# A change to a kernel

A Trainium2 kernel in raw Bass. Each change is traced through the code before it is run; then its result is given, and at the end why.

## The inputs

From the reference program:

~~~python
kernel_name = 'mk_flamingo_gated_d2_seqx_r8_b63ef2'
~~~

The reference program's inputs, by name, type and shape:

~~~text
x: float32 [8, 256, 256]
ctx_2048: float32 [8, 64, 256]
g_xattn: float32 [2]
g_ffn: float32 [2]
L0_xattn_Wq: float32 [256, 256]
L0_xattn_Wg: float32 [256, 256]
L0_xattn_bg: float32 [256]
L0_xattn_Wkv: float32 [512, 256]
L0_xattn_Wo: float32 [256, 256]
L0_ffn_router_w: float32 [8, 256]
L0_ffn_w_gate: float32 [8, 256, 176]
L0_ffn_w_up: float32 [8, 256, 176]
L0_ffn_w_down: float32 [8, 176, 256]
L0_ffn_sw_gate: float32 [256, 704]
L0_ffn_sw_up: float32 [256, 704]
L0_ffn_sw_down: float32 [704, 256]
L0_ffn_shared_gate_w: float32 [256]
L1_xattn_Wq: float32 [256, 256]
L1_xattn_bq: float32 [256]
L1_xattn_Wkv: float32 [256, 512]
L1_xattn_bkv: float32 [512]
L1_xattn_Wp: float32 [256, 256]
L1_xattn_bp: float32 [256]
L1_ffn_router_w: float32 [16, 256]
L1_ffn_gate_w: float32 [16, 176, 256]
L1_ffn_up_w: float32 [16, 176, 256]
L1_ffn_down_w: float32 [16, 256, 176]
L1_ffn_shared_gate_w: float32 [704, 256]
L1_ffn_shared_up_w: float32 [704, 256]
L1_ffn_shared_down_w: float32 [256, 704]
L1_ffn_se_gate_w: float32 [1, 256]
~~~

## The kernel

This version passes the check below. Parts that the changes do not touch are left out, as marked.

~~~python
from contextlib import ExitStack
import concourse.bass as bass
from concourse import mybir
F32 = mybir.dt.float32
F16 = mybir.dt.float16
I32 = mybir.dt.int32
U32 = mybir.dt.uint32
ACT = mybir.ActivationFunctionType
ALU = mybir.AluOpType
AX = mybir.AxisListType.X
P = 128
D = 256
C = D // P
HEADS, HD = 16, 16
MAGIC = 1.5 * 2.0 ** 23
SW = 256.0
# ... lines 17 to 22 left out
        self.sem, self.start = sem, start
def gated_flamingo(nc, a, out, stage=99):
    T = a["x"].shape[0]
    NT = T // P
# ... lines 27 to 31 left out
    EI = a["dn0"].shape[1]
    EG = 2 * EI
    EC = EI // 2
    SI = a["sdn0"].shape[0]
    SG = 2 * SI
    SCH = SG // P
    SFULL = SI // P
# ... lines 39 to 45 stand in the diff
        def sb(name, shape, dt=F32):
            return ctx.enter_context(nc.sbuf_tensor("sb_" + name, shape, dt))
        def sem(name):
            return ctx.enter_context(nc.semaphore(name))
        PS = ctx.enter_context(nc.psum_tensor("PS", [P, 8, 512], F32))
        x_sb = sb("x_sb", [P, NT, D])
        idf = sb("idf", [P, P])
# ... lines 53 to 65 left out
        EXP_COLS = 16 * (2 * C * EG + 2 * 2 * D)
        region = sb("region", [P, EXP_COLS], F16)
        reg32 = region[:, :].bitcast(F32)
        half = EXP_COLS // 2
        GU = (region[:, half:half + 8 * 4 * EG // 1].rearrange("p (e h c n) -> p e h c n", e=8, h=2, c=C),
              region[:, 0:16 * 4 * EG].rearrange("p (e h c n) -> p e h c n", e=16, h=2, c=C))
        DN = (region[0:EC, half + 8 * 4 * EG:EXP_COLS].rearrange("p (e h c n) -> p e h c n", e=8, h=2, c=2),
              region[0:EC, 16 * 4 * EG:EXP_COLS].rearrange("p (e h c n) -> p e h c n", e=16, h=2, c=2))
        sgu = sb("sgu", [P, 2, C, SG], F16)
        sdn = sb("sdn", [P, 2, SFULL + 1, D], F16)
        stg = sb("stg", [P, 4, 2 * EG])
        xnT = sb("xnT", [P, 2, C, T], F16)
# ... lines 78 to 97 left out
        wk1 = sb("wk1", [P, 4, 512])
        wkh = sb("wkh", [P, 8, 512], F16)
        w0_as_f32 = wa0[:, :, :, :].rearrange("p h c n -> p (h c n)").bitcast(F32)
        xg = w0_as_f32.rearrange("p (r d) -> p r d", d=D)
# ... lines 102 to 110 left out
        slotu = sb("slotu", [P, 4, NT], U32)
        wsel = sb("wsel", [P, 4, NT])
        sgate = sb("sgate", [P, NT])
        texp = sb("texp", [1, max(NS)], I32)
        texpf = sb("texpf", [1, max(NS)])
        phase = sem("phase")
# ... lines 117 to 123 left out
        shared_ready = [sem(f"shared_ready{l}") for l in range(2)]
        experts_ready = [sem(f"experts_ready{l}") for l in range(2)]
        shared_used = sem("shared_used"); experts_used = sem("experts_used")
# ... lines 127 to 130 left out
        def steps(eng, total, unroll, lead, tail, fn):
            rounds = (total - lead - tail) // unroll
            for s in range(lead):
                fn(0, s)
            with eng.Fori(0, rounds) as i:
                for s in range(unroll):
                    fn(i * unroll, lead + s)
            for s in range(lead + rounds * unroll, total):
                fn(0, s)
        def at_least(eng, s, base, n):
            if isinstance(base, int) and base + n <= 0:
                return
            assert isinstance(base, int) or n > 0, "a wait on a register's value has to be positive"
            if isinstance(s, Count):
                s, n = s.sem, n + s.start
            if isinstance(base, int):
                if base + n > 0:
                    eng.wait_ge(s, base + n)
            else:
                eng.wait_ge(s, base + n)
        def meet(eng, n):
            eng.drain().then_inc(phase, 1)
            eng.wait_ge(phase, 3 * n)
        w0f, w1f, ctxf = reg32[:, 0:2560], reg32[:, 2560:4608], reg32[:, 4608:5632]
        rwf = [reg32[:, 5632:5632 + C * 9], reg32[:, 5664:5664 + C * 17]]
        def inside(base, s, lo, hi):
            return not isinstance(base, int) or lo <= base + s < hi
# ... lines 158 to 169 left out
        def stats(t):
            xt = x_sb[:, t, :] if isinstance(t, int) else x_sb[:, t, :].rearrange("p o d -> p (o d)")
            m = mv[:, t, :] if isinstance(t, int) else mv[:, t, :].rearrange("p o d -> p (o d)")
            nc.vector.bn_stats(bst[:, :], xt)
            nc.vector.drain()
            nc.vector.bn_aggr(mv1[:, :], bst[:, :])
            nc.vector.drain()
            nc.vector.tensor_copy(m, mv1[:, :])
        def stats_end(n):
            nc.vector.drain()
            nc.vector.tensor_scalar(ve[:, :], mv[:, :, 1], LN_EPS, None, ALU.add).then_inc(stats_ready, 1)
        def mm3(out_, lhs, rhs, more=False, begun=False):
            for c in range(C):
                for n, (i, j) in enumerate(HL):
                    last = nc.tensor.matmul(out_, lhs(i, c), rhs(j, c), start=(c == 0 and n == 0 and not begun),
                                            stop=(c == C - 1 and n == 2 and not more))
            return last
        KSH = SFULL + 1
        BLK = T // 512
        def both(name, *first):
            s = sem(name)
            return Count(s, 0), Count(s, first[0])
# ... lines 192 to 198 left out
        r_exp = both("r_exp", 1)
        r_sel = both("r_sel", 1)
        r_count = both("r_count", 1)
        r_slots = both("r_slots", 1)
        s_gu = both("s_gu", BLK * KSH)
        s_silu = both("s_silu", BLK * KSH)
        s_h = both("s_h", BLK * KSH)
        s_hh = both("s_hh", BLK * KSH)
# ... lines 207 to 227 stand in the diff
            for t in range(NT + 1):
                if t < NT:
                    at_least(pe, r_xn[l], 0, t + 1)
                    if t >= 2:
                        at_least(pe, r_xl[l], 0, t - 1)
                    for c in range(C):
                        last = nc.tensor.transpose(PS[:, t % 2, c * P:(c + 1) * P], xnf[:, t, c * P:(c + 1) * P], idf[:, :])
                    last.then_inc(r_xT[l].sem, 1)
                if t >= 1:
# ... lines 237 to 240 left out
                    mm3(PS[:, 2 + (t - 1) % 2, 0:n], lambda i, c: xnT[:, i, c, (t - 1) * P:t * P],
                        lambda j, c: rw[l][:, j, c, :]).then_inc(r_lg[l].sem, 1)
            at_least(pe, r_sel[l], 0, 1)
            cnt = PS[:, 0, 0:(NT + 1) * E[l]]
            nc.tensor.matmul(cnt, tri[:, :], selm[:, :, 0:E[l]], start=True, stop=False, skip_group_check=True)
            for t in range(NT):
                last = nc.tensor.matmul(PS[:, 0, (t + 1) * E[l]:(NT + 1) * E[l]], ones_h[:, :],
# ... lines 248 to 254 stand in the diff
                nc.scalar.activation(xnT[:, 0, :, t * P:(t + 1) * P],
                                     PS[:, t % 2, 0:D].rearrange("p (c n) -> p c n", c=C), ACT.Copy).then_inc(r_xh[l].sem, 1)
# ... lines 257 to 263 stand in the diff
            for t in range(NT + 2):
                if t < NT:
                    nc.vector.tensor_scalar(xnf[:, t, :], x_sb[:, t, :], mv[:, t, 0:1], rstd[:, t:t + 1],
                                            ALU.subtract, ALU.mult).then_inc(r_xn[l].sem, 1)
                if 1 <= t <= NT:
                    at_least(dve, r_xh[l], 0, t)
                    s = slice((t - 1) * P, t * P)
                    nc.vector.tensor_tensor(xnT[:, 1, :, s], PS[:, (t - 1) % 2, 0:D].rearrange("p (c n) -> p c n", c=C),
                                            xnT[:, 0, :, s], ALU.subtract).then_inc(r_xl[l].sem, 1)
# ... lines 273 to 280 left out
            nc.vector.tensor_tensor(ex[:, :, 0:n], L, bc(sm[:, 0, :], n), ALU.subtract).then_inc(r_shift[l].sem, 1)
# ... lines 282 to 335 left out
            for k in range(k_):
                nc.vector.scalar_tensor_tensor(hot, R, float(k), slotv[:, :, 0:n], ALU.is_equal, ALU.mult)
                dve.drain()
                nc.vector.tensor_reduce(slotk[:, k, :], hot, AX, ALU.add)
                dve.drain()
            nc.vector.tensor_copy(slotu[:, 0:k_, :], slotk[:, 0:k_, :])
            w = wk1[:, :, :].rearrange("p a b -> p (a b)")[0:1, 0:NS[l] * n].rearrange("p (j e) -> p j e", e=n)
            nc.vector.tensor_tensor(w, bc(tileno[:, 0:NS[l]], n), sm[0:1, 5:6, 0:n].broadcast_to([1, NS[l], n]), ALU.is_ge)
            dve.drain()
            nc.vector.tensor_reduce(texpf[:, 0:NS[l]], w, AX, ALU.add)
# ... lines 346 to 367 stand in the diff
            for t in range(NT):
                for k in range(TOPK[l]):
# ... lines 370 to 561 stand in the diff
        q_int = sem("q_int"); q_T = sem("q_T"); q_ready = sem("q_ready")
        h_qk = sem("h_qk"); h_max = sem("h_max"); h_exp = sem("h_exp"); h_int = sem("h_int"); h_pT = sem("h_pT")
        h_pc = sem("h_pc"); h_pv = sem("h_pv")
# ... lines 565 to 622 left out
        def quantise(dve, x_, y_, s_, r_, n, scale=1.0):
# ... lines 624 to 635 left out
        def attn1_keys_dve(dve):
# ... lines 637 to 652 left out
            for t in range(KT):
# ... lines 654 to 664 left out
                kk = wkh[:, 4 + t, :].rearrange("p (h i d) -> p h i d", i=2, d=HD)
                nc.vector.tensor_copy(kk[:, :, 0, :], k3)
                dve.drain()
                nc.vector.tensor_tensor(kk[:, :, 1, :], k3, kk[:, :, 0, :], ALU.subtract).then_inc(p_kq, 1)
        def row_of(base, s, ap):
            if isinstance(base, int):
                return ap[:, base + s]
            v = ap[:, bass.ds(base + s, 1)]
# ... lines 673 to 679 stand in the diff
                for c in range(C):
                    last = nc.tensor.transpose(PS[:, 7, c * P:(c + 1) * P], q_row[:, c * P:(c + 1) * P], idf[:, :])
                last.then_inc(q_xT, 1)
            def query_products(tb, ts):
                at_least(pe, q_xl, tb, ts + 1)
                mm3(PS[:, 7, 0:D], lambda i, c: q_hl[:, i, c * P:(c + 1) * P],
# ... lines 686 to 738 left out
            def step(base, s):
# ... lines 740 to 753 left out
                if inside(base, ts, 1, NT + 1):
# ... lines 755 to 757 left out
                        project(base, ts - 1)
            queries(0, 0)
            query_products(0, 0)
# ... lines 761 to 767 stand in the diff
            n = (NT - 3) // 2
            with eng.Fori(0, n) as i:
                for s in range(2 * PAIRS, 4 * PAIRS):
                    step(i * 2, s)
            for s in range(2 * PAIRS, (NT - 2 * n + 1) * PAIRS + 1):
# ... lines 773 to 779 stand in the diff
                nc.scalar.activation(q_hl[:, 0, :], PS[:, 7, 0:D], ACT.Copy).then_inc(q_xh, 1)
            def query_copies(tb, ts):
                at_least(act, q_T, tb, ts + 1)
                nc.scalar.activation(q_iT[ts % 2].rearrange("p g n -> p (g n)"), PS[:, 7, :].bitcast(F16)[:, 0:2 * D],
                                     ACT.Copy).then_inc(q_ready, 1)
            def exponentials(base, s):
# ... lines 786 to 789 left out
                for h in range(2):
                    head = 2 * pair + h
                    last = nc.scalar.activation(h_e[u][:, h, :], PS[:, 2 * u + h, :], ACT.Exp, bias=h_nb[u][:, h:h + 1],
                                                scale=q_s[v][:, head:head + 1], accum_out=o_sum[v][:, head:head + 1])
                last.then_inc(h_exp, 1)
            def copies(base, s):
# ... lines 796 to 798 left out
                nc.scalar.activation(h_T[u].rearrange("p a b -> p (a b)"), PS[:, 4 + u, :].bitcast(F16),
                                     ACT.Copy).then_inc(h_pc, 1)
            def output_high(tb, ts):
                at_least(act, o_T, tb, ts + 1)
                at_least(act, o_y, tb, ts)
                for c in range(C):
                    last = nc.scalar.activation(o_hl[:, 0, c * P:(c + 1) * P], PS[:, 7, c * P:(c + 1) * P], ACT.Copy,
                                                scale=sv[:, c:c + 1])
                last.then_inc(o_hi, 1)
            def step(base, s):
# ... lines 809 to 813 left out
                if inside(base, ts, 0, NT - 1):
# ... lines 815 to 817 left out
                        query_copies(base, ts + 1)
                if inside(base, ts, 1, NT + 1) and pair == 6:
                    output_high(base, ts - 1)
# ... lines 821 to 830 stand in the diff
                nc.vector.tensor_scalar(q_row, row_of(tb, ts, x_sb), row_of(tb, ts, mv)[:, 0:1],
                                        row_of(tb, ts, rstd)[:, 0:1] if not isinstance(tb, int) else rstd[:, tb + ts:tb + ts + 1],
                                        ALU.subtract, ALU.mult).then_inc(q_xn, 1)
            def queries_low(tb, ts):
                at_least(dve, q_xh, tb, ts + 1)
                at_least(dve, q_ps, tb, ts)
                nc.vector.tensor_tensor(q_hl[:, 1, :], PS[:, 7, 0:D], q_hl[:, 0, :], ALU.subtract).then_inc(q_xl, 1)
            def query_integers(tb, ts):
# ... lines 839 to 846 left out
                nc.vector.tensor_scalar(q_i.rearrange("p (h i d) -> p h i d", i=2, d=HD),
                                        q_t.rearrange("p (h d) -> p h d", d=HD).unsqueeze(2).broadcast_to([P, HEADS, 2, HD]),
                                        MAGIC, -MAGIC, ALU.add, ALU.add).then_inc(q_int, 1)
# ... lines 850 to 860 left out
            def integers(base, s):
# ... lines 862 to 864 left out
                nc.vector.tensor_scalar(h_p[u], h_e[u], MAGIC, -MAGIC, ALU.add, ALU.add).then_inc(h_int, 1)
# ... lines 866 to 882 left out
            def update(tb, ts):
                at_least(dve, o_y, tb, ts + 1)
                xt = row_of(tb, ts, x_sb)
                nc.vector.scalar_tensor_tensor(xt, PS[:, 7, 0:D], tgw[:, 1:2], xt, ALU.mult, ALU.add)
                dve.drain()
                nc.vector.tensor_tensor(xt, xt, bp[:, :], ALU.add).then_inc(o_x, 1)
# ... lines 889 to 913 left out
                        query_integers(base, ts + 1)
            queries(0, 0)
            queries_low(0, 0)
# ... lines 917 to 923 stand in the diff
                         a["ctxT"].rearrange("(c p) n -> p c n", c=C)).then_inc(ld_ctx, 16)
            sp.dma_start(w0f.rearrange("p (c n) -> p c n", c=C),
                         a["wa0"].rearrange("(c p) n -> p c n", c=C)).then_inc(ld_w0, 16)
            sp.dma_start(x_sb[:, :, :], a["x"].rearrange("(t p) d -> p t d", p=P)).then_inc(ld_x, 16)
            sp.dma_start(g4[:, 0:2], a["g_xattn"].rearrange("(o n) -> o n", o=1).broadcast_to([P, 2])).then_inc(ld_small, 16)
            sp.dma_start(g4[:, 2:4], a["g_ffn"].rearrange("(o n) -> o n", o=1).broadcast_to([P, 2])).then_inc(ld_small, 16)
            for dst, name in ((bq, "bq"), (bk, "bk"), (bp, "bp")):
                sp.dma_start(dst[:, :], a[name].rearrange("(o n) -> o n", o=1).broadcast_to([P, D])).then_inc(ld_small, 16)
            sp.dma_start(bv[:, :], a["bvT"]).then_inc(ld_small, 16)
            sp.dma_start(bg[:, :], a["bgT"]).then_inc(ld_small, 16)
# ... lines 934 to 938 left out
            if stage >= 3:
                sp.wait_ge(const_ready, 1)
                for l in range(2):
                    v = xs[l].rearrange("(p r) d -> p r d", p=P)
                    sp.dma_start(v, zero[:, :].unsqueeze(1).broadcast_to([P, NS[l], D])).then_inc(zeroed[l], 16)
# ... lines 944 to 947 left out
            def load_layer(l, r0):
# ... lines 949 to 956 left out
                def two_experts(base, s):
                    for k in range(2):
                        e = base * 2 + 2 * s + k if isinstance(base, int) else bass.ds(base * 2 + (2 * s + k), 1)
                        ge = a[f"gu{l}"][e] if isinstance(base, int) else a[f"gu{l}"][e, :, :].rearrange("o h n -> (o h) n")
                        de = a[f"dn{l}"][e] if isinstance(base, int) else a[f"dn{l}"][e, :, :].rearrange("o h n -> (o h) n")
                        load(2 * k, (base, r0 + 2 + s), ge.rearrange("(c p) n -> p c n", c=C), 2 * EG)
                        load(2 * k + 1, (base, r0 + 2 + s), de.rearrange("(c p) n -> p c n", c=2), 2 * D, EC)
                steps(sp, E[l] // 2, 1, 0, 0, two_experts)
            if stage >= 3:
                load_layer(0, 0)
                ffn_dma(sp, 0)
            if stage >= 6:
# ... lines 969 to 979 stand in the diff
            pl.wait_ge(stg_loaded[slot], seen)
            w = stg[0:rows, slot, 0:cols]
            s = swb[0:rows, 0:1].broadcast_to([rows, cols])
            nc.gpsimd.tensor_tensor(hi, w, s, ALU.mult)
            nc.gpsimd.tensor_tensor(w, w, s, ALU.mult)
            pl.drain()
            return nc.gpsimd.tensor_tensor(lo, w, hi, ALU.subtract).then_inc(stg_split[slot], 1)
        def split_layer(pl, l, r0):
            if l == 1:
                pl.wait_ge(shared_used, 1)
# ... lines 990 to 997 left out
            pl.drain().then_inc(shared_ready[l], 1)
            if l == 1:
                pl.wait_ge(experts_used, 1)
# ... lines 1001 to 1006 left out
            pl.drain().then_inc(experts_ready[l], 1)
        @block.gpsimd
        def _(pl):
# ... lines 1010 to 1018 left out
            pl.drain()
# ... lines 1020 to 1029 left out
            pl.drain()
# ... lines 1031 to 1033 left out
            pl.drain().then_inc(const_ready, 1)
            for n in range(1 if stage < 2 else 2 if stage < 4 else 3 if stage < 5 else 4):
# ... lines 1036 to 1041 left out
                pl.wait_ge(stats_ready, n + 1)
# ... lines 1043 to 1048 left out
        def _(act):
            act.wait_ge(ld_ctx, 16)
            nc.scalar.activation(ctxT[:, 0].rearrange("p c n -> p (c n)"), ctxf, ACT.Copy).then_inc(hi_done, 1)
            act.wait_ge(ld_w0, 16)
            nc.scalar.activation(wa0[:, 0].rearrange("p c n -> p (c n)"), w0f, ACT.Copy, scale=SW).then_inc(hi_done, 1)
            act.wait_ge(ld_w1, 16)
            nc.scalar.activation(wa1[:, 0].rearrange("p c n -> p (c n)"), w1f, ACT.Copy, scale=SW).then_inc(hi_done, 1)
            act.wait_ge(ld_rw, 32)
            for l in range(2):
                nc.scalar.activation(rw[l][:, 0].rearrange("p c n -> p (c n)"), rwf[l], ACT.Copy, scale=SW).then_inc(hi_done, 1)
            act.wait_ge(ld_small, 112)
            nc.scalar.activation(tg[:, :], g4[:, :], ACT.Tanh).then_inc(tg_ready, 1)
            for t in range(KT):
# ... lines 1062 to 1067 left out
                nc.scalar.activation(wkh[:, 2 * u, 0:D], PS[:, u, D:2 * D], ACT.Copy, scale=1 / SW).then_inc(kv_parts, 1)
                act.wait_ge(kv_k, t + 1)
                nc.scalar.activation(wkh[:, 2 * u + 1, 0:D], wk1[:, 2 * u + 1, 0:D], ACT.Copy).then_inc(kv_kh, 1)
                for b in (2 * t, 2 * t + 1):
                    act.wait_ge(sum_f, b + 1)
                    nc.scalar.activation(KV[:, 0, b].rearrange("p m k e -> p (m k e)"), la_t[b % 2],
                                         ACT.Copy).then_inc(sum_hi, 1)
            meet(act, 1)
            if stage >= 1:
                def batch(base, s):
                    u = s % 2
                    if inside(base, s, 0, NB):
                        at_least(act, a_xT, base, s + 1)
                        nc.scalar.activation(la_xh, PS[:, 0, :], ACT.Copy).then_inc(a_xh, 1)
# ... lines 1082 to 1092 left out
                        nc.scalar.activation(la_ph, la_phi, ACT.Copy).then_inc(a_phih, 1)
                    if inside(base, s, 1, NB + 1):
# ... lines 1095 to 1099 left out
                        nc.scalar.activation(la_oh, la_og, ACT.Copy).then_inc(a_ogh, 1)
# ... lines 1101 to 1113 left out
        def _(dve):
            nc.vector.memset(z_eps[:, :], Z_EPS)
            dve.wait_ge(hi_done, 1)
            nc.vector.tensor_tensor(ctxT[:, 1].rearrange("p c n -> p (c n)"), ctxf,
                                    ctxT[:, 0].rearrange("p c n -> p (c n)"), ALU.subtract).then_inc(lo_done, 1)
# ... lines 1119 to 1130 left out
            for t in range(KT):
                u = t % 2
                dve.wait_ge(kv_parts, t + 1)
                nc.vector.scalar_tensor_tensor(wk1[:, 2 * u + 1, 0:D], wk1[:, 2 * u, 0:D], 1.0, wk1[:, 2 * u, D:2 * D],
                                               ALU.min, ALU.add).then_inc(kv_k, 1)
# ... lines 1136 to 1154 left out
            if stage >= 1:
                dve.wait_ge(rstd_ready, 1)
                def normalise(base, s):
                    at_least(dve, a_xT, base, s - 1)
                    for i in range(2):
                        row = 2 * (s % 2) + i
                        if isinstance(base, int):
                            t = 2 * (base + s) + i
                            xt, m, r = x_sb[:, t, :], mv[:, t, 0:1], rstd[:, t:t + 1]
                        else:
                            t = bass.ds(base * 2 + (2 * s + i), 1)
                            xt, m, r = x_sb[:, t, :].rearrange("p o d -> p (o d)"), mv[:, t, 0], rstd[:, t]
                        last = nc.vector.tensor_scalar(xnf[:, row, :], xt, m, r, ALU.subtract, ALU.mult)
                    last.then_inc(a_xn, 1)
                def batch(base, s):
# ... lines 1170 to 1181 left out
                    if inside(base, s, 1, NB + 1):
# ... lines 1183 to 1195 left out
                        for i in range(2):
                            t = 2 * b + i if b is not None else bass.ds(base * 2 + (2 * (s - 1) + i), 1)
                            xt = x_sb[:, t, :] if b is not None else x_sb[:, t, :].rearrange("p o d -> p (o d)")
# ... lines 1199 to 1348 left out
~~~

## The check

Each version is built for the chip and then run in the instruction-level simulator with its race detector on. The run must end, and the outputs must be finite and agree with the reference within bounds. A version can fail by a data race, a semaphore race, a deadlock, NaN or inf, wrong values, a read of memory that it has not written, or a refusal by the build. The simulator fills memory that was never written with NaN and refuses most reads of bytes that still belong to an earlier tile.

## Change 1, to the kernel above

~~~diff
--- before.py
+++ after.py
@@ -39,7 +39,8 @@
     SREM = SI - SFULL * P
     E = (a["gu0"].shape[0], a["gu1"].shape[0])
     TOPK = (2, 4)
-    NS = tuple((T * TOPK[l] + E[l] * (P - 1)) // P for l in range(2))
+    NG = tuple(((T * TOPK[l] + E[l] * (P - 1)) // P + 1) // 2 for l in range(2))
+    NS = tuple(2 * n for n in NG)
     xs = [nc.dram_tensor(f"expert_in_{l}", [NS[l] * P, D], F32, kind="Internal").ap() for l in range(2)]
     ys = [nc.dram_tensor(f"expert_out_{l}", [NS[l] * P, D], F32, kind="Internal").ap() for l in range(2)]
     with ExitStack() as ctx:
@@ -207,21 +208,22 @@
         s_hl = both("s_hl", BLK * KSH)
         s_d = both("s_d", BLK * KSH)
         s_accr = both("s_accr", BLK)
-        e_xT = both("e_xT", NS[0])
-        e_xh = both("e_xh", NS[0])
-        e_xl = both("e_xl", NS[0])
-        e_gu = both("e_gu", NS[0])
-        e_silu = both("e_silu", NS[0])
-        e_h = both("e_h", NS[0])
-        e_hT = both("e_hT", NS[0])
-        e_hh = both("e_hh", NS[0])
-        e_hl = both("e_hl", NS[0])
-        e_d = both("e_d", NS[0])
-        e_y = both("e_y", NS[0])
-        e_ld = list(zip(*(both(f"e_ld{u}", 16 * ((NS[0] + 1 - u) // 2)) for u in range(2))))
-        e_st = list(zip(*(both(f"e_st{u}", 16 * ((NS[0] + 1 - u) // 2)) for u in range(2))))
-        c_ld = list(zip(*(both(f"c_ld{r}", 16 * len(range(r, NT * TOPK[0], 6))) for r in range(6))))
-        c_used = both("c_used", NT * TOPK[0])
+        e_xT = both("e_xT", NG[0])
+        e_xh = both("e_xh", NG[0])
+        e_xl = both("e_xl", NG[0])
+        e_gu = both("e_gu", NG[0])
+        e_silu = both("e_silu", NG[0])
+        e_h = both("e_h", NG[0])
+        e_hT = both("e_hT", NG[0])
+        e_hh = both("e_hh", NG[0])
+        e_hl = both("e_hl", NG[0])
+        e_d = both("e_d", NG[0])
+        e_y = both("e_y", NG[0])
+        e_ld = list(zip(*(both(f"e_ld{u}", 16 * (NG[0] // 2)) for u in range(2))))
+        e_st = list(zip(*(both(f"e_st{u}", 16 * (NG[0] // 2)) for u in range(2))))
+        RING = (4, 2)
+        c_ld = list(zip(*(both(f"c_ld{r}", 16 * TOPK[0] * NT // RING[0]) for r in range(RING[0]))))
+        c_used = both("c_used", NT)
         scattered = both("scattered", 16 * NT * TOPK[0])
         def route_pe(pe, l):
             n = E[l] + 1
@@ -248,7 +250,7 @@
                                         selm[:, t:t + 1, 0:E[l]].broadcast_to([P, NT - t, E[l]]),
                                         start=False, stop=(t == NT - 1), skip_group_check=True)
             last.then_inc(r_count[l].sem, 1)
-            meet(pe, 3 + 5 * l)
+            meet(pe, 3 + 4 * l)
         def route_act(act, l):
             for t in range(NT):
                 at_least(act, r_xT[l], 0, t + 1)
@@ -257,7 +259,7 @@
             at_least(act, r_shift[l], 0, 1)
             nc.scalar.activation(ex[:, :, 0:E[l]], ex[:, :, 0:E[l]], ACT.Exp)
             nc.scalar.activation(sm[:, 1, :], lg[:, :, E[l]], ACT.Exp, scale=-1.0).then_inc(r_exp[l].sem, 1)
-            meet(act, 3 + 5 * l)
+            meet(act, 3 + 4 * l)
         def route_dve(dve, l):
             n, k_ = E[l], TOPK[l]
             dve.wait_ge(rstd_ready, 2 + 2 * l)
@@ -346,22 +348,23 @@
             dve.drain()
             nc.vector.tensor_scalar(texp[:, 0:NS[l]], texpf[:, 0:NS[l]], float(n - 1), None, ALU.min)
             dve.drain().then_inc(r_slots[l].sem, 1)
-            meet(dve, 3 + 5 * l)
-        def tile_rows(ap, base, s):
-            v = ap.rearrange("(t p) d -> t p d", p=P)
+            meet(dve, 3 + 4 * l)
+        def group_rows(ap, base, s):
+            v = ap.rearrange("(g n p) d -> g p n d", p=P, n=2)
             return v[base + s] if isinstance(base, int) else \
-                v[bass.ds(base + s, 1), :, :].rearrange("o p d -> (o p) d")
+                v[bass.ds(base + s, 1), :, :, :].rearrange("o p n d -> (o p) n d")
         def ffn_dma(sp, l):
             at_least(sp, scattered[l], 0, 16 * NT * TOPK[l])
-            def slot_tile(base, s):
+            def group(base, s):
                 u = s % 2
-                if inside(base, s, 0, NS[l]):
+                if inside(base, s, 0, NG[l]):
                     at_least(sp, e_xT[l], base, s - 1)
-                    sp.dma_start(xg[:, u, :], tile_rows(xs[l], base, s)).then_inc(e_ld[l][u].sem, 16)
-                if inside(base, s, 2, NS[l] + 2):
-                    at_least(sp, e_y[l], base, s - 1)
-                    sp.dma_start(tile_rows(ys[l], base, s - 2), xg[:, 2 + u, :]).then_inc(e_st[l][u].sem, 16)
-            steps(sp, NS[l] + 2, 2, 2, 2, slot_tile)
+                    sp.dma_start(xg[:, 2 * u:2 * u + 2, :], group_rows(xs[l], base, s)).then_inc(e_ld[l][u].sem, 16)
+                if inside(base, s, 4, NG[l] + 4):
+                    at_least(sp, e_y[l], base, s - 3)
+                    sp.dma_start(group_rows(ys[l], base, s - 4), xg[:, 4 + 2 * u:6 + 2 * u, :])\
+                        .then_inc(e_st[l][u].sem, 16)
+            steps(sp, NG[l] + 4, 2, 4, 4, group)
         def ffn_pool(pl, l):
             at_least(pl, r_slots[l], 0, 1)
             pl.wait_ge(zeroed[l], 16)
@@ -370,192 +373,189 @@
                     nc.gpsimd.indirect_dma_start(xs[l][:, :], bass.IndirectOffsetOnAxis(ap=slotu[:, k, t:t + 1], axis=0),
                                                  xnf[:, t, :], None).then_inc(scattered[l].sem, 16)
             for u in range(2):
-                at_least(pl, e_st[l][u], 0, 16 * ((NS[l] + 1 - u) // 2))
-            for n in range(NT * TOPK[l]):
-                t, k, r = n // TOPK[l], n % TOPK[l], n % 6
-                if n >= 6:
-                    at_least(pl, c_used[l], 0, n - 5)
-                nc.gpsimd.indirect_dma_start(xg[:, 4 + r, :], None, ys[l][:, :],
-                                             bass.IndirectOffsetOnAxis(ap=slotu[:, k, t:t + 1], axis=0))\
-                    .then_inc(c_ld[l][r].sem, 16)
+                at_least(pl, e_st[l][u], 0, 16 * (NG[l] // 2))
+            for t in range(NT):
+                r = t % RING[l]
+                at_least(pl, c_used[l], 0, t + 1 - RING[l])
+                for k in range(TOPK[l]):
+                    nc.gpsimd.indirect_dma_start(xg[:, r * TOPK[l] + k, :], None, ys[l][:, :],
+                                                 bass.IndirectOffsetOnAxis(ap=slotu[:, k, t:t + 1], axis=0))\
+                        .then_inc(c_ld[l][r].sem, 16)
+        HALF = BLK // 2 * KSH
+        def halves(half, fn):
+            for s in range(half * HALF, (half + 1) * HALF + 1):
+                fn(s, s < (half + 1) * HALF, s > half * HALF)
         def ffn_pe(pe, l):
-            pe.wait_ge(shared_ready[l], 1)
-            def shared_step(base, s):
+            def shared_step(s, front, back):
                 u, k, b = s % 2, s % KSH, s // KSH
-                q6 = base * KSH
-                if inside(base, b, 0, BLK):
-                    at_least(pe, s_h[l], q6, s - 1)
-                    lo_ = (base + b) * 512 if isinstance(base, int) else None
-                    rhs = (lambda j, c: xnT[:, j, c, lo_:lo_ + 512]) if lo_ is not None else \
-                        (lambda j, c: xnT[:, j, c, bass.ds(base * 512 + b * 512, 512)])
+                if front:
+                    at_least(pe, s_h[l], 0, s - 1)
                     for h in range(2 if k < SFULL else 1):
-                        last = mm3(PS[:, 2 * u + h, :], lambda i, c: sgu[:, i, c, (2 * k + h) * P:(2 * k + h + 1) * P], rhs)
+                        last = mm3(PS[:, 2 * u + h, :], lambda i, c: sgu[:, i, c, (2 * k + h) * P:(2 * k + h + 1) * P],
+                                   lambda j, c: xnT[:, j, c, b * 512:(b + 1) * 512])
                     last.then_inc(s_gu[l].sem, 1)
-                if inside(base, s, 1, 10 ** 6):
+                if back:
                     kd, v = (s - 1) % KSH, (s - 1) % 2
                     r = P if kd < SFULL else SREM
-                    at_least(pe, s_hh[l], q6, s)
-                    at_least(pe, s_hl[l], q6, s)
+                    at_least(pe, s_hh[l], 0, s)
+                    at_least(pe, s_hl[l], 0, s)
                     if kd == 0:
-                        at_least(pe, s_accr[l], base, (s - 1) // KSH)
+                        at_least(pe, s_accr[l], 0, (s - 1) // KSH)
                     for i in range(4):
                         for n, (h, j) in enumerate(HL):
                             last = nc.tensor.matmul(PS[:, 4 + i, 0:D], wkh[0:r, 2 * h + v, i * P:(i + 1) * P],
                                                     sdn[0:r, j, kd, :], start=(kd == 0 and n == 0),
                                                     stop=(kd == KSH - 1 and n == 2))
                     last.then_inc(s_d[l].sem, 1)
-            blocks(pe, shared_step)
-            pe.drain().then_inc(shared_used, 1)
-            meet(pe, 4 + 5 * l)
+            pe.wait_ge(shared_ready[l], 1)
+            halves(0, shared_step)
             pe.wait_ge(experts_ready[l], 1)
             at_least(pe, r_slots[l], 0, 1)
+            at_least(pe, s_accr[l], 0, BLK // 2)
             def transposes(base, s):
                 at_least(pe, e_ld[l][s % 2], base * 8, 16 * (s // 2 + 1))
-                at_least(pe, e_xl[l], base, s - 1)
-                for c in range(C):
-                    last = nc.tensor.transpose(PS[:, s % 2, c * P:(c + 1) * P], xg[:, s % 2, c * P:(c + 1) * P], idf[:, :])
+                for n in range(2):
+                    for c in range(C):
+                        last = nc.tensor.transpose(PS[:, 4 + s % 2, (2 * n + c) * P:(2 * n + c + 1) * P],
+                                                   xg[:, 2 * (s % 2) + n, c * P:(c + 1) * P], idf[:, :])
                 last.then_inc(e_xT[l].sem, 1)
-            def expert(base, s):
-                j = slice(base + s, base + s + 1) if isinstance(base, int) else bass.ds(base + s, 1)
-                return pe.value_load(texp[0:1, j], min_val=0, max_val=E[l] - 1)
-            def slot_tile(base, s):
+            def experts(base, s):
+                j = slice(2 * (base + s), 2 * (base + s) + 2) if isinstance(base, int) else bass.ds(base * 2 + 2 * s, 2)
+                return nc.values_load_multi_w_load_instructions(
+                    texp[0:1, j], [mybir.EngineType.PE], min_val=0, max_val=E[l] - 1,
+                    skip_runtime_bounds_check_because="the table's entries are clamped to E - 1 where it is written")[1]
+            def group(base, s):
                 u = s % 2
-                if inside(base, s, 0, NS[l]):
-                    e = expert(base, s)
-                    at_least(pe, e_xh[l], base, s + 1)
+                if inside(base, s, 0, NG[l] - 1):
+                    transposes(base, s + 1)
+                if inside(base, s, 0, NG[l]):
+                    e = experts(base, s)
                     at_least(pe, e_xl[l], base, s + 1)
-                    at_least(pe, e_h[l], base, s - 1)
-                    mm3(PS[:, 2 + u, 0:EG], lambda i, c: wkh[:, u, i * D + c * P:i * D + (c + 1) * P],
-                        lambda h, c: GU[l][:, bass.ds(e, 1), h, c, :].rearrange("p o n -> p (o n)")).then_inc(e_gu[l].sem, 1)
-                    if inside(base, s, 0, NS[l] - 1):
-                        transposes(base, s + 1)
-                if inside(base, s, 1, NS[l] + 1):
-                    v = (s - 1) % 2
-                    e = expert(base, s - 1)
-                    at_least(pe, e_hh[l], base, s)
-                    at_least(pe, e_hl[l], base, s)
-                    at_least(pe, e_y[l], base, s - 2)
-                    mm3(PS[:, 6 + v, 0:D], lambda i, c: wkh[0:EC, 2 + v, i * D + c * P:i * D + (c + 1) * P],
-                        lambda h, c: DN[l][:, bass.ds(e, 1), h, c, :].rearrange("p o n -> p (o n)")).then_inc(e_d[l].sem, 1)
-                if inside(base, s, 0, NS[l]):
-                    at_least(pe, e_h[l], base, s + 1)
-                    at_least(pe, e_hl[l], base, s - 1)
-                    for c in range(C):
-                        last = nc.tensor.transpose(PS[0:EC, 4 + u, c * P:(c + 1) * P],
-                                                   wk1[:, 2 + u, c * EC:(c + 1) * EC], idf[:, :])
+                    for n in range(2):
+                        last = mm3(PS[:, 2 * u + n, 0:EG], lambda i, c: wkh[:, 2 * u + i, (2 * n + c) * P:(2 * n + c + 1) * P],
+                                   lambda h, c: GU[l][:, bass.ds(e[n], 1), h, c, :].rearrange("p o n -> p (o n)"))
+                    last.then_inc(e_gu[l].sem, 1)
+                at_least(pe, e_y[l], base, s - 2)
+                if inside(base, s, 1, NG[l] + 1):
+                    at_least(pe, e_h[l], base, s)
+                    for n in range(2):
+                        for c in range(C):
+                            last = nc.tensor.transpose(PS[0:EC, 6, (2 * n + c) * P:(2 * n + c + 1) * P],
+                                                       wk1[:, 3 - u, n * EI + c * EC:n * EI + (c + 1) * EC], idf[:, :])
                     last.then_inc(e_hT[l].sem, 1)
+                if inside(base, s, 2, NG[l] + 2):
+                    e = experts(base, s - 2)
+                    for n in range(2):
+                        last = mm3(PS[:, 7, n * D:(n + 1) * D],
+                                   lambda i, c: wkh[0:EC, 4 + 2 * u + i, (2 * n + c) * P:(2 * n + c + 1) * P],
+                                   lambda h, c: DN[l][:, bass.ds(e[n], 1), h, c, :].rearrange("p o n -> p (o n)"))
+                    last.then_inc(e_d[l].sem, 1)
             transposes(0, 0)
-            steps(pe, NS[l] + 1, 2, 3, 2, slot_tile)
+            steps(pe, NG[l] + 2, 2, 4, 3, group)
             pe.drain().then_inc(experts_used, 1)
-            meet(pe, 5 + 5 * l)
-        def blocks(eng, fn):
-            fn(0, 0)
-            fn(0, 1)
-            with eng.Fori(0, BLK - 1) as i:
-                for s in range(2, KSH + 2):
-                    fn(i, s)
-            for s in range(2, KSH + 1):
-                fn(BLK - 1, s)
+            at_least(pe, e_y[l], 0, NG[l])
+            halves(1, shared_step)
+            pe.drain().then_inc(shared_used, 1)
+            meet(pe, 4 + 4 * l)
         def ffn_act(act, l):
-            def shared_step(base, s):
-                u, k, b = s % 2, s % KSH, s // KSH
-                q6 = base * KSH
-                if inside(base, b, 0, BLK):
+            def shared_step(s, front, back):
+                if front:
+                    u, k = s % 2, s % KSH
                     r = P if k < SFULL else SREM
-                    at_least(act, s_gu[l], q6, s + 1)
-                    at_least(act, s_h[l], q6, s - 1)
+                    at_least(act, s_gu[l], 0, s + 1)
+                    at_least(act, s_h[l], 0, s - 1)
                     nc.scalar.activation(wk1[0:r, u, :], PS[0:r, 2 * u, :], ACT.Silu, scale=1 / SW).then_inc(s_silu[l].sem, 1)
-                    at_least(act, s_h[l], q6, s + 1)
-                    at_least(act, s_d[l], q6, s - 1)
+                    at_least(act, s_h[l], 0, s + 1)
+                    at_least(act, s_d[l], 0, s - 1)
                     nc.scalar.activation(wkh[0:r, u, :], wk1[0:r, 2 + u, :], ACT.Copy).then_inc(s_hh[l].sem, 1)
-            blocks(act, shared_step)
-            meet(act, 4 + 5 * l)
+            halves(0, shared_step)
             def high_x(base, s):
                 at_least(act, e_xT[l], base, s + 1)
-                at_least(act, e_gu[l], base, s - 1)
-                nc.scalar.activation(wkh[:, s % 2, 0:D], PS[:, s % 2, 0:D], ACT.Copy).then_inc(e_xh[l].sem, 1)
-            def slot_tile(base, s):
+                nc.scalar.activation(wkh[:, 2 * (s % 2), :], PS[:, 4 + s % 2, :], ACT.Copy).then_inc(e_xh[l].sem, 1)
+            def group(base, s):
                 u = s % 2
-                at_least(act, e_gu[l], base, s + 1)
-                at_least(act, e_h[l], base, s - 1)
-                nc.scalar.activation(wk1[:, u, 0:EI], PS[:, 2 + u, 0:EI], ACT.Silu, scale=1 / SW).then_inc(e_silu[l].sem, 1)
-                if inside(base, s, 0, NS[l] - 1):
+                if inside(base, s, 0, NG[l] - 1):
                     high_x(base, s + 1)
-                at_least(act, e_hT[l], base, s + 1)
-                at_least(act, e_d[l], base, s - 1)
-                nc.scalar.activation(wkh[0:EC, 2 + u, 0:D], PS[0:EC, 4 + u, 0:D], ACT.Copy).then_inc(e_hh[l].sem, 1)
+                if inside(base, s, 0, NG[l]):
+                    at_least(act, e_gu[l], base, s + 1)
+                    at_least(act, e_h[l], base, s - 1)
+                    nc.scalar.activation(wk1[:, u, 0:EG].rearrange("p (n i) -> p n i", n=2), PS[:, 2 * u:2 * u + 2, 0:EI],
+                                         ACT.Silu, scale=1 / SW).then_inc(e_silu[l].sem, 1)
+                if inside(base, s, 1, NG[l] + 1):
+                    at_least(act, e_hT[l], base, s)
+                    nc.scalar.activation(wkh[0:EC, 6 - 2 * u, :], PS[0:EC, 6, :], ACT.Copy).then_inc(e_hh[l].sem, 1)
             high_x(0, 0)
-            steps(act, NS[l], 2, 2, 1, slot_tile)
-            meet(act, 5 + 5 * l)
+            steps(act, NG[l] + 1, 2, 4, 2, group)
+            halves(1, shared_step)
+            meet(act, 4 + 4 * l)
         def ffn_dve(dve, l):
-            def shared_out(base, b):
-                at_least(dve, s_d[l], base * KSH, (b + 1) * KSH)
+            def shared_out(b):
+                at_least(dve, s_d[l], 0, (b + 1) * KSH)
                 for i in range(4):
-                    if isinstance(base, int):
-                        t = 4 * (base + b) + i
-                        xt, g = x_sb[:, t, :], sgate[:, t:t + 1]
-                    else:
-                        t = bass.ds(base * 4 + (4 * b + i), 1)
-                        xt, g = x_sb[:, t, :].rearrange("p o d -> p (o d)"), sgate[:, t]
-                    last = nc.vector.scalar_tensor_tensor(xt, PS[:, 4 + i, 0:D], g, xt, ALU.mult, ALU.add)
+                    t = 4 * b + i
+                    last = nc.vector.scalar_tensor_tensor(x_sb[:, t, :], PS[:, 4 + i, 0:D], sgate[:, t:t + 1], x_sb[:, t, :],
+                                                          ALU.mult, ALU.add)
                 last.then_inc(s_accr[l].sem, 1)
-            def shared_step(base, s):
+            def combine(t):
+                r = t % RING[l]
+                at_least(dve, c_ld[l][r], 0, 16 * TOPK[l] * (t // RING[l] + 1))
+                for k in range(TOPK[l]):
+                    dve.drain()
+                    last = nc.vector.scalar_tensor_tensor(x_sb[:, t, :], xg[:, r * TOPK[l] + k, :], wsel[:, k, t:t + 1],
+                                                          x_sb[:, t, :], ALU.mult, ALU.add)
+                last.then_inc(c_used[l].sem, 1)
+                if l == 0:
+                    dve.drain()
+                    stats(t)
+            def shared_step(s, front, back):
                 u, k, b = s % 2, s % KSH, s // KSH
-                q6 = base * KSH
-                if k == 1 and inside(base, b, 1, 10 ** 6) and s > KSH:
-                    shared_out(base, b - 1)
-                if inside(base, b, 0, BLK):
+                if front:
                     r = P if k < SFULL else SREM
-                    at_least(dve, s_silu[l], q6, s + 1)
-                    at_least(dve, s_hh[l], q6, s - 1)
+                    at_least(dve, s_silu[l], 0, s + 1)
+                    at_least(dve, s_hh[l], 0, s - 1)
                     up = PS[0:r, 2 * u + 1, :] if k < SFULL else PS[SREM:2 * SREM, 2 * u, :]
                     nc.vector.scalar_tensor_tensor(wk1[0:r, 2 + u, :], up, 1 / SW, wk1[0:r, u, :],
                                                    ALU.mult, ALU.mult).then_inc(s_h[l].sem, 1)
-                    at_least(dve, s_hh[l], q6, s + 1)
-                    at_least(dve, s_d[l], q6, s - 1)
+                    at_least(dve, s_hh[l], 0, s + 1)
+                    at_least(dve, s_d[l], 0, s - 1)
                     nc.vector.tensor_tensor(wkh[0:r, 2 + u, :], wk1[0:r, 2 + u, :], wkh[0:r, u, :],
                                             ALU.subtract).then_inc(s_hl[l].sem, 1)
-            blocks(dve, shared_step)
-            shared_out(BLK - 1, 0)
-            meet(dve, 4 + 5 * l)
+                if back and k == 0:
+                    shared_out(b - 1)
+                if front and s >= HALF + 1:
+                    combine(s - HALF - 1)
+            halves(0, shared_step)
             def low_x(base, s):
                 at_least(dve, e_xh[l], base, s + 1)
-                at_least(dve, e_gu[l], base, s - 1)
-                nc.vector.tensor_tensor(wkh[:, s % 2, D:2 * D], PS[:, s % 2, 0:D], wkh[:, s % 2, 0:D],
+                nc.vector.tensor_tensor(wkh[:, 2 * (s % 2) + 1, :], PS[:, 4 + s % 2, :], wkh[:, 2 * (s % 2), :],
                                         ALU.subtract).then_inc(e_xl[l].sem, 1)
-            def slot_tile(base, s):
+            def group(base, s):
                 u = s % 2
-                if inside(base, s, 0, NS[l]):
+                if inside(base, s, 0, NG[l] - 1):
+                    low_x(base, s + 1)
+                if inside(base, s, 0, NG[l]):
                     at_least(dve, e_silu[l], base, s + 1)
-                    at_least(dve, e_hT[l], base, s - 1)
-                    nc.vector.scalar_tensor_tensor(wk1[:, 2 + u, 0:EI], PS[:, 2 + u, EI:EG], 1 / SW, wk1[:, u, 0:EI],
+                    nc.vector.scalar_tensor_tensor(wk1[:, 2 + u, 0:EG].rearrange("p (n i) -> p n i", n=2),
+                                                   PS[:, 2 * u:2 * u + 2, EI:EG], 1 / SW,
+                                                   wk1[:, u, 0:EG].rearrange("p (n i) -> p n i", n=2),
                                                    ALU.mult, ALU.mult).then_inc(e_h[l].sem, 1)
-                    if inside(base, s, 0, NS[l] - 1):
-                        low_x(base, s + 1)
-                if inside(base, s, 1, NS[l] + 1):
-                    v = (s - 1) % 2
-                    at_least(dve, e_d[l], base, s)
-                    at_least(dve, e_st[l][v], base * 8, 16 * ((s - 1) // 2))
-                    nc.vector.tensor_copy(xg[:, 2 + v, :], PS[:, 6 + v, 0:D]).then_inc(e_y[l].sem, 1)
-                if inside(base, s, 0, NS[l]):
-                    at_least(dve, e_hh[l], base, s + 1)
+                if inside(base, s, 1, NG[l] + 1):
+                    at_least(dve, e_hh[l], base, s)
+                    nc.vector.tensor_tensor(wkh[0:EC, 7 - 2 * u, :], PS[0:EC, 6, :], wkh[0:EC, 6 - 2 * u, :],
+                                            ALU.subtract).then_inc(e_hl[l].sem, 1)
+                if inside(base, s, 2, NG[l] + 2):
                     at_least(dve, e_d[l], base, s - 1)
-                    nc.vector.tensor_tensor(wkh[0:EC, 2 + u, D:2 * D], PS[0:EC, 4 + u, 0:D], wkh[0:EC, 2 + u, 0:D],
-                                            ALU.subtract).then_inc(e_hl[l].sem, 1)
+                    at_least(dve, e_st[l][u], base * 8, 16 * ((s - 2) // 2))
+                    nc.vector.tensor_copy(xg[:, 4 + 2 * u:6 + 2 * u, :].rearrange("p n d -> p (n d)"), PS[:, 7, :])\
+                        .then_inc(e_y[l].sem, 1)
             low_x(0, 0)
-            steps(dve, NS[l] + 1, 2, 3, 2, slot_tile)
-            for n in range(NT * TOPK[l]):
-                t, k, r = n // TOPK[l], n % TOPK[l], n % 6
-                at_least(dve, c_ld[l][r], 0, 16 * (n // 6 + 1))
-                dve.drain()
-                nc.vector.scalar_tensor_tensor(x_sb[:, t, :], xg[:, 4 + r, :], wsel[:, k, t:t + 1], x_sb[:, t, :],
-                                               ALU.mult, ALU.add).then_inc(c_used[l].sem, 1)
-                if k == TOPK[l] - 1 and l == 0:
-                    dve.drain()
-                    stats(t)
+            steps(dve, NG[l] + 2, 2, 4, 3, group)
+            halves(1, shared_step)
+            for t in range(HALF - 1, NT):
+                combine(t)
             if l == 0:
                 stats_end(2)
-            meet(dve, 5 + 5 * l)
+            meet(dve, 4 + 4 * l)
         p_v = sem("p_v"); p_vq = sem("p_vq"); p_vT = sem("p_vT"); p_vd = sem("p_vd"); p_k = sem("p_k")
         p_kq = sem("p_kq"); p_kT = sem("p_kT"); p_kd = sem("p_kd"); p_zero = sem("p_zero")
         q_xn = sem("q_xn"); q_xT = sem("q_xT"); q_xh = sem("q_xh"); q_xl = sem("q_xl"); q_ps = sem("q_ps")
@@ -673,7 +673,7 @@
             return v if len(ap.shape) == 2 else v.rearrange("p o d -> p (o d)")
         def attn1_pe(pe):
             attn1_keys_pe(pe)
-            meet(pe, 6)
+            meet(pe, 5)
             def queries(tb, ts):
                 at_least(pe, q_xn, tb, ts + 1)
                 at_least(pe, o_x, tb, ts - 2)
@@ -761,7 +761,7 @@
             query_transposes(0, 0)
             logits(0, 0)
             tiles(pe, step)
-            meet(pe, 7)
+            meet(pe, 6)
         def tiles(eng, step):
             for s in range(2 * PAIRS):
                 step(0, s)
@@ -773,7 +773,7 @@
                 step(2 * n, s)
         def attn1_act(act):
             attn1_keys_act(act)
-            meet(act, 6)
+            meet(act, 5)
             def queries(tb, ts):
                 at_least(act, q_xT, tb, ts + 1)
                 at_least(act, q_ps, tb, ts)
@@ -821,10 +821,10 @@
             queries(0, 0)
             query_copies(0, 0)
             tiles(act, step)
-            meet(act, 7)
+            meet(act, 6)
         def attn1_dve(dve):
             attn1_keys_dve(dve)
-            meet(dve, 6)
+            meet(dve, 5)
             dve.wait_ge(rstd_ready, 3)
             def queries(tb, ts):
                 at_least(dve, q_xT, tb, ts)
@@ -917,7 +917,7 @@
             query_integers(0, 0)
             tiles(dve, step)
             stats_end(3)
-            meet(dve, 7)
+            meet(dve, 6)
         @block.sync
         def _(sp):
             sp.dma_start(ctxf.rearrange("p (c n) -> p c n", c=C),
@@ -969,11 +969,11 @@
                 load_layer(1, 2 + E[0] // 2)
                 ffn_dma(sp, 1)
                 for t in range(NT):
-                    at_least(sp, c_used[1], 0, TOPK[1] * (t + 1))
+                    at_least(sp, c_used[1], 0, t + 1)
                     sp.dma_start(out.rearrange("(t p) d -> t p d", p=P)[t], x_sb[:, t, :]).then_inc(out_done, 16)
                 sp.wait_ge(out_done, 16 * NT)
             else:
-                sp.wait_ge(phase, 3 * {0: 1, 1: 2, 2: 3, 3: 5, 4: 7, 5: 8}[stage])
+                sp.wait_ge(phase, 3 * {0: 1, 1: 2, 2: 3, 3: 4, 4: 6, 5: 7}[stage])
                 sp.dma_start(out.rearrange("(t p) d -> p t d", p=P), x_sb[:, :, :]).then_inc(out_done, 16)
                 sp.wait_ge(out_done, 16)
         def split_on_pool(pl, slot, seen, cols, hi, lo, rows=P):
~~~

### Trace

1. Hunks in order.
- NG and NS: slot tiles are paired, with NS = 2*NG.
- Semaphore counts: the e_* counts use NG, c_ld uses RING, c_used uses NT, and e_ld/e_st use 16*(NG//2).
- Route: meet numbers become 3+4*l.
- group_rows and ffn_dma: xg rows 0-3 are loaded and rows 4-7 stored, with the store four steps late.
- ffn_pool: the gather ring uses xg rows 0-7.
- ffn_pe: the shared FFN is split into halves around the experts. Expert banks are 0-3 (gate/up), 4-5 (xT), 6 (hT) and 7 (down), and the waits change.
- ffn_act and ffn_dve: same structure, with wkh rows 0-3 for x, wkh rows 4-7 for h, and wk1 rows 0-3.
- Combine is interleaved with the second shared half.
- attn1 and stage meets are renumbered 4, 5, 6 and 7; the output waits on c_used t+1.

2. Does every count close? The router widths 9 and 17 give E = 8 and 16. NG[0] = (2*NT+7+1)//2 = NT+4, and NG[1] = (4*NT+15+1)//2 = 2*NT+8. NT is a multiple of 4, so both are even. Each parity then sees NG/2 loads and stores, which agrees with 16*(NG//2). Each c_ld[r] gets TOPK*NT/RING increments of 16. The second layer's starts therefore match.

3. Does xg have enough rows? w0f has 2560 fp32 columns for C*n, so wa0 with its two halves is 5120 f16 per half pair, or 10 rows of 256 fp32. Rows 0-7 fit. The ring uses r*TOPK+k: 3*2+1 = 7 for l=0 and 1*4+3 = 7 for l=1. The gathers wait for both e_st totals. Those stores follow every e_y, so the transposes reading rows 0-3 are over as well.

4. Meets: route is 3, FFN 4, attn1 5 and 6, route again 3+4 = 7, FFN 8. The sequence has no gap, and the stage table {3:4, 4:6, 5:7} follows it.

5. SP: load s waits `e_xT >= s-1`, and store s-4 waits `e_y >= s-3`. At s=4 it loads group 4 into rows 0-1 after transposes(2), then stores group 0 after e_y=1. DVE's copy of group 2 wants e_st[0] >= 16, which is store 0. That store needs e_xT >= 3, which PE gives in group(1). No cycle forms. At the last trip, s=NG+3, only store NG-1 runs, with e_y >= NG.

6. First hand-over, shared to expert. PE's last back step waits s_hh and s_hl >= HALF, so banks 0-3, wk1 and the hh/hl reads are finished. Bank 4 was read by shared_out, and `at_least(pe, s_accr[l], 0, BLK // 2)` covers it. ACT's write of wkh[0] waits e_xT >= 1, which comes from a TensorE transpose issued after the shared matmuls. The Trainium skill's TensorE page says matmuls start and complete in program order. This hand-over is covered.

7. Expert x path. transposes(s+1) overwrites bank 4+(s+1)%2, last read by high_x(s-1) and low_x(s-1). PE group s-1 waited `e_xl >= s`, which is low_x(s-1). For gate/up at s, banks 2u and 2u+1 were last read by h(s-2), count s-1. Group s-1 waited `e_h >= s-1`. For s=2 this is e_h >= 1 in group(1), a genuine wait. Covered, first trips included.

8. Expert h path: what orders bank 6 and wkh 4-7? The removed code had `at_least(pe, e_hh...)` and `at_least(pe, e_hl...)` before the down matmul, and an e_hl wait before the transposes. For its h transposes and down matmul the new PE group has only `at_least(pe, e_y[l], base, s - 2)` and `at_least(pe, e_h[l], base, s)`. Nothing on PE waits for e_hh or e_hl in the expert part.

9. Middle trip, s=6. PE waits e_y >= 4, the copy of group 3, made in DVE group(5). DVE group(5) does low_x(6), h(5), hl(4), then the copy of 3. VectorE's queue is strict FIFO, so e_y=4 follows hl(4), which itself followed e_hh for 4. Bank 6 is free for hT(5), and wkh[4], wkh[5] are ready for down(4). The e_y wait stands in for e_hl here.
 At s=3, e_y >= 1 is the copy of 0 in DVE group(2), after hl(1). hT(2) and down(1) are covered.

10. First trip with a down matmul, s=2, base=0. The wait is n = 0, and `if isinstance(base, int) and base + n <= 0: return` emits nothing. This return happens before the layer start is added, so l=1 is equally bare. PE group(2) is:
- transposes(3);
- wait e_xl >= 3, gate/up(2) into banks 0,1;
- wait e_h >= 2;
- hT(1) into `PS[0:EC, 6, ...]`;
- down(0), reading wkh[0:EC, 4] and wkh[0:EC, 5] into bank 7.

11. Does either remaining wait imply hl(0)? DVE group(1) issues low_x(2) (e_xl=3), then h(1) (e_h=2), then waits e_hh >= 1 and issues hl(0): `wkh[0:EC, 7 - 2 * u]` with u=1 is row 5, reading bank 6 and row 4. Both counts PE awaits are raised before hl(0).
 ACT group(1) issues high_x(2), silu(1), then hh(0): `wkh[0:EC, 6 - 2 * u]`, row 4, from bank 6. h(1) needs silu(1) only, so hh(0) is not implied either.
 Could e_ld help? transposes(3) waits e_ld[1] >= 32; that load waits e_xT >= 2, raised by PE in group(0), before hT(0). It says nothing of hh or hl.

12. So PE may write bank 6 with hT(1) while ACT or DVE still reads hT(0) there, on the same bank and the same quadrants. down(0) may also read wkh[4] and wkh[5] before or during their writes. PE's 24 gate/up matmuls make some delay, but time is not an order; a happens-before detector has no edge between these accesses.

13. Remaining places. ACT's hh(s-1) overwrites wkh rows last read by down(s-3); e_hT >= s comes after it on PE. DVE's bank 7 copy at s waits e_d >= s-1, right for group s-2. PE's down at s needs the copy of s-3, which is e_y >= s-2, right.
 Second hand-over: PE waits e_y >= NG before halves(1), so the banks and wk1/wkh are free.
 Combine covers t = 0..HALF-2 inside the half and HALF-1..NT-1 after. With KSH=6 and NT=16, for example, HALF=12: shared_out(2) runs at s=18 and combine(8) at s=21, with a drain ahead of each accumulation in combine.

14. Operands: the Silu reading two banks is legal for ScalarE, and a PSUM plus SBUF pair is legal for VectorE. The texp pair load reads two clamped entries below NS. The signature of `values_load_multi_w_load_instructions` is not printed and is not judged. The lines placing split_layer(1) against ffn_pool(0) are left out.

15. Weighing: the missing edge at s=2 exists on every schedule and in both layers. Wrong values or stale reads would need unlucky timing, and no cycle was found. The forecast is that the race detector reports bank 6 or wkh rows 4-5 at the third expert group.

Verdict before the run: it fails with a data race (chance of passing: 7 in 100).

### Result

The version failed with a data race.

~~~text
PsumBankConflict: PSUM bank conflict (core 0): PE WRITE(PS) and the earlier DVE READ(PS) both use PSUM bank 6, partitions 0-31, and nothing orders them: the earlier instruction is DVE instruction #359 and engine PE is only synchronized with DVE instructions through #358.
Prior Instruction I-3210 : DVE TensorTensor wait:S[e_hh]>=1 out=[dt.float16@sb_wkh_set+2560:[[4096, 88], [1, 512]]] in=[dt.float32@PS_set+3072:[[4096, 88], [1, 512]], dt.float16@sb_wkh_set+2048:[[4096, 88], [1, 512]]] op=AluOpType.subtract  update:S[e_hl]++1
Current Instruction I-6278 :  PE Matmult wait:S[e_h]>=2 out=[dt.float32@PS_set+3072:[[4096, 88], [1, 128]]] in=[dt.float32@sb_idf_set:[[128, 128], [1, 128]], dt.float32@sb_wk1_set+1536:[[2048, 128], [1, 88]]] start_tensor_calc=True stop_tensor_calc=True is_transpose=True tile_size=(128, 128) tile_position=(0, 0) 
~~~

## Trying a fix

Steps 8 and 10 to 12 found this fault. DVE #359 is hl(0), which waits e_hh >= 1 and reads bank 6; PE's hT(1) writes that bank after e_h >= 2, which reaches only DVE #358, h(1). PE lacks a wait on e_hl.

~~~diff
--- before.py
+++ after.py
@@ -437,4 +437,5 @@
                     last.then_inc(e_gu[l].sem, 1)
                 at_least(pe, e_y[l], base, s - 2)
+                at_least(pe, e_hl[l], base, s - 1)
                 if inside(base, s, 1, NG[l] + 1):
                     at_least(pe, e_h[l], base, s)
~~~

At s=2 PE now waits e_hl >= 1 before both hT(1) and down(0), and hl(0) follows hh(0) through e_hh. Later trips need hl(s-2), issued in DVE group(s-1) from values PE gave in its group s-1, so no cycle forms. The last trip asks for NG, the exact total. Loop trips start at s=4, so the register wait stays positive. The remaining risk is a hidden second fault in left-out lines or the interleaved combine. Chance of passing: 80 in 100.

The patched version passed the check.

The pass confirms that ordering PE's hT(1) and down(0) after hl(0) removes the reported conflict, and no second fault showed. The patched version was not run on a chip. The one line cures the fault and covers hT(1) and down(0) in both layers. From s=3 on, the e_y wait already implies it, so it adds no order there. The overlap of PE's hT(1) and down(0) with hh(0) and hl(0) is given up, and that overlap was the fault.

## Why change 1 failed

Two engines that use one PSUM bank and quadrant need an order between them; the message states this rule. The Trainium skill's PSUM page agrees: TensorE writing while VectorE reads one bank and quadrant raises `PSUM_COLLISION`. Before the change, `at_least(pe, e_hl[l], base, s - 1)` stood ahead of PE's h transposes. A chip is exposed whenever the two overlap (not run).

The trace in hindsight. The forecast before the first run was right, and by the real cause. Steps 10 and 11 decided it: the vanished e_y wait at s=2, and DVE raising e_xl=3 and e_h=2 before hl(0).

Step 12 is false in "PE's 24 gate/up matmuls": mm3 issues C*3 = 6, and two calls per group make 12. The finding does not rest on that number.

The failing run settles bank 6 at s=2 in layer 0. It did not reach layer 1, or down(0) reading wkh rows 4 and 5 too early. The patched version has neither fault, since `at_least(pe, e_hl[l], base, s - 1)` precedes both accesses. Step 14 left the signature of `values_load_multi_w_load_instructions` open; the build accepted it. The left-out split_layer order stays unseen in the print, but the patched version passes the check.

To carry over. When a software pipeline drops a direct wait and relies on a later stage's semaphore, evaluate the substitute on the first trips. If its count there is zero and the helper emits nothing, find which remaining wait orders each reused PSUM bank and operand buffer.
